# A change to a kernel

A Trainium2 kernel in raw Bass. Each change is traced through the code before it is run; then its result is given, and at the end why.

## The inputs

From the reference program:

~~~python
kernel_name = 'mk_seq_preln_d1_jaxref_r8_fe7940'
_drawn_inputs = setup_inputs
def setup_inputs(seed: int=0):
    np.random.seed(seed)
    _w = jnp.asarray
    def _L0_attn_setup():
        import jax, jax.numpy as jnp
        import numpy as np
        EMBED_DIM = 128
        NUM_HEADS = 16
        HEAD_DIM = EMBED_DIM // NUM_HEADS
        key = jax.random.key(seed)
        k1, k2, k3 = jax.random.split(key, 3)
        inputs = jax.random.normal(k1, (4, 256, EMBED_DIM), dtype=jnp.float32)
        rotation_params = jax.random.normal(k2, (NUM_HEADS, HEAD_DIM), dtype=jnp.float32)
        entangle_params = jax.random.normal(k3, (NUM_HEADS, HEAD_DIM), dtype=jnp.float32)
        return {'inputs': inputs, 'rotation_params': rotation_params, 'entangle_params': entangle_params}
    _L0_attn_in = _L0_attn_setup()
    def _L0_ffn_setup():
        import jax, jax.numpy as jnp
        import numpy as np
        def _bitlinear(x, w_latent):
            scale = jax.lax.stop_gradient(jnp.clip(jnp.mean(jnp.abs(w_latent), axis=1, keepdims=True), 1e-05, None))
            tern = jnp.clip(jnp.round(w_latent / scale), -1.0, 1.0)
            w = w_latent + jax.lax.stop_gradient(tern - w_latent)
            return x @ (w * scale).T
        key = jax.random.key(seed)
        ks = jax.random.split(key, 6)
        dim, hidden, rank = (128, 512, 16)
        B, S = (4, 512)
        x = jax.random.normal(ks[0], (B, S, dim), dtype=jnp.float32)
        w_fc = 0.02 * jax.random.normal(ks[1], (hidden, dim), dtype=jnp.float32)
        w_proj = 0.02 * jax.random.normal(ks[2], (dim, hidden), dtype=jnp.float32)
        u = 0.02 * jax.random.normal(ks[3], (hidden, rank), dtype=jnp.float32)
        v = 0.02 * jax.random.normal(ks[4], (rank, dim), dtype=jnp.float32)
        fast_b = jax.random.normal(ks[5], (rank, rank), dtype=jnp.float32)
        gate = jnp.float32(0.05)
        return {'x': x, 'fast_b': fast_b, 'w_fc': w_fc, 'w_proj': w_proj, 'u': u, 'v': v, 'gate': gate}
    _L0_ffn_in = _L0_ffn_setup()
    _d = {'L0_attn_inputs': _L0_attn_in['inputs'], 'L0_attn_rotation_params': _L0_attn_in['rotation_params'], 'L0_attn_entangle_params': _L0_attn_in['entangle_params'], 'L0_ffn_fast_b': _L0_ffn_in['fast_b'], 'L0_ffn_w_fc': _L0_ffn_in['w_fc'], 'L0_ffn_w_proj': _L0_ffn_in['w_proj'], 'L0_ffn_u': _L0_ffn_in['u'], 'L0_ffn_v': _L0_ffn_in['v'], 'L0_ffn_gate': _L0_ffn_in['gate']}
    _x0 = _d['L0_attn_inputs']
    _d['L0_attn_inputs'] = jax.random.normal(jax.random.fold_in(jax.random.key(seed), 1), (4, 1024, 128), dtype=_x0.dtype)
    del _x0
    return _d
def setup_inputs(seed=0):
    import zlib
    import numpy as np
    out = dict(_drawn_inputs(seed))
    spreads = {}
    factors = {'L0_ffn_fast_b': 8.0,
     'L0_ffn_w_fc': 5.756,
     'L0_ffn_w_proj': 4.62,
     'L0_ffn_u': 8.0,
     'L0_ffn_v': 8.0}
    for name, (base, spread) in spreads.items():
        noise = np.random.default_rng([zlib.crc32(name.encode()), seed]).standard_normal(out[name].shape)
        drawn = base * np.exp(spread * noise) if base else spread * noise
        out[name] = jnp.asarray(drawn.astype(out[name].dtype))
    for name, factor in factors.items():
        out[name] = (out[name] * factor).astype(out[name].dtype)
    return out
~~~

## The kernel

This version passes the check below.

~~~python
from contextlib import ExitStack
import concourse.bass as bass
from concourse import mybir
F32, BF16, I32 = mybir.dt.float32, mybir.dt.bfloat16, mybir.dt.int32
ACT = mybir.ActivationFunctionType
ALU = mybir.AluOpType
AX_X = mybir.AxisListType.X
B, T, C, H = 4, 1024, 128, 16
D = C // H
P = 128
TILES = T // P
HG = 4
GROUPS = B * H // HG
STEPS = GROUPS // 2
HALF = 512
PARTS = 6
ROWS = 6 * D
SROWS = ROWS + 3
VW = 32
HID, RANK = 512, 16
HC = HID // P
FT = 2
EPS = 1e-5
SHIFT_LIMIT = 40.0
MAGIC = float(0x5F3759DF)
WARM_UP = 24
SPLIT_TILES = 6
ST = SPLIT_TILES * P
BOUNDS = 1 + B * H
TAIL = TILES // 2
LAG = 4
def build(nc, x_in, rot, ent, fast_b, w_fc, w_proj, u_in, v_in, gate, out):
    q_dram = nc.dram_tensor("q_scratch", (C, 6, B * T), BF16, kind="Internal").ap()
    k_dram = nc.dram_tensor("k_scratch", (C, 6, B * T), BF16, kind="Internal").ap()
    shift_dram = nc.dram_tensor("shift_scratch", (B * H, 3, T), BF16, kind="Internal").ap()
    with ExitStack() as ctx:
        def sb(name, shape, dt=F32):
            return ctx.enter_context(nc.sbuf_tensor(name, shape, dt))
        def sem(name):
            return ctx.enter_context(nc.semaphore(name))
        psum = ctx.enter_context(nc.psum_tensor("psum", [P, 4096], F32))
        score_ps = [psum[:, 0:1024], psum[:, 1024:2048]]
        o_ps = psum[:, 2048:3072]
        aux_ps = psum[:, 3072:4096]
        X = sb("X", [P, B * TILES, C])
        XN = sb("XN", [P, B * TILES, C])
        staged = sb("staged", [P, SPLIT_TILES, C])
        split = sb("split", [P, PARTS, T], BF16)
        wx, rest_k, rest_q = (sb(n, [P, T]) for n in ("wx", "rest_k", "rest_q"))
        later = sb("later_split", [P, PARTS, ST], BF16)
        later_wx, later_k, later_q = (sb(n, [P, ST]) for n in ("later_wx", "later_rest_k", "later_rest_q"))
        bounds = sb("bounds", [P, BOUNDS])
        by_tile = sb("bounds_by_tile", [P, TILES, H])
        shift_rows = sb("shift_rows", [BOUNDS, 3, T], BF16)
        QT = [sb(f"QT{k}", [P, 2, T], BF16) for k in range(2)]
        KT = [sb(f"KT{k}", [P, 2, T], BF16) for k in range(2)]
        V = [sb(f"V{k}", [P, TILES, HG, VW]) for k in range(2)]
        E = sb("E", [P, 2, HG, T])
        o_sb = sb("o_sb", [P, T])
        att = sb("att", [P, TILES, HG, D])
        rden = sb("rden", [P, TILES, HG])
        bn = sb("bn", [P, B * TILES, 6])
        mv = sb("mv", [P, B * TILES, 2])
        var = sb("var", [P, B * TILES])
        rstd = sb("rstd", [P, B * TILES])
        nt = sb("nt", [P, B * TILES])
        nmr = sb("neg_mean_over_deviation", [P, B * TILES])
        fbn, fmv = sb("fbn", [P, FT, 6]), sb("fmv", [P, FT, 2])
        fvar, frstd, fnt = sb("fvar", [P, FT]), sb("frstd", [P, FT]), sb("fnt", [P, FT])
        fn = sb("fn", [P, FT, C])
        fT = sb("fT", [P, FT * P])
        relu = sb("relu", [P, HC, FT * P])
        relu2 = sb("relu2", [P, HC, FT * P])
        y = [sb(f"y{k}", [P, FT, C]) for k in range(2)]
        ident = sb("ident", [P, P])
        rot_c, ent_c, w_c = (sb(n, [P, 1]) for n in ("rot_c", "ent_c", "w_c"))
        rot_r, ent_r, w_r, wabs = (sb(n, [P, C]) for n in ("rot_r", "ent_r", "w_r", "w_abs"))
        credit = sb("credit", [P, 16])
        bmax = sb("bmax", [BOUNDS, 1])
        bneg = sb("bneg", [BOUNDS, 1])
        flag = sb("flag", [1, 1], I32)
        zrow = sb("zrow", [BOUNDS, T], BF16)
        weights = sb("weights", [P, 2, HID])
        wfc = weights[:, 0, :].rearrange("p (c n) -> p c n", c=HC)
        wpj = weights[:, 1, :]
        staged_w = sb("staged_weights", [P, HID])
        weights_T = sb("weights_T", [P, 2, HID])
        W1 = weights_T[:, 0, :]
        W2 = weights_T[:, 1, :].rearrange("p (c n) -> p c n", c=HC)
        wa, wb = sb("wa", [P, 512]), sb("wb", [P, 512])
        ws, wh = sb("ws", [P, HC]), sb("wh", [P, HC])
        wnh = sb("wnh", [P, HC])
        u_sb = sb("u_sb", [P, HC, RANK])
        v_sb = sb("v_sb", [RANK, C])
        fb_sb = sb("fb_sb", [RANK, RANK])
        fbT = sb("fbT", [RANK, RANK])
        fbv = sb("fbv", [RANK, C])
        uT = sb("uT", [RANK, HID])
        gate_c = sb("gate_c", [RANK, 1])
        low_rank = sb("low_rank", [P, HID])
        rmax = sb("rmax", [P, HG, TILES])
        nmax = sb("nmax", [HG * TILES, P])
        nres = sb("nres", [HG * TILES, P])
        nparts = sb("nparts", [HG * TILES, 3, P], BF16)
        s_x = [sem(f"s_x{b}") for b in range(B)]
        s_w = sem("s_weights_loaded")
        s_lw = sem("s_low_rank_weights_loaded")
        s_wc = sem("s_rot_ent_loaded")
        s_const = sem("s_constants")
        s_preset = sem("s_operands_preset")
        s_norm = sem("s_normed")
        s_xt = sem("s_x_transposed")
        s_split = sem("s_act_split")
        s_rest_k = sem("s_rest_k")
        s_rest_q = sem("s_rest_q")
        s_klow = sem("s_k_low_part")
        s_qlow = sem("s_q_low_part")
        s_parts = sem("s_parts_stored")
        s_stat = sem("s_statistics")
        s_sq = sem("s_squares")
        s_wsq = sem("s_weighted_squares")
        s_bt = sem("s_bounds_by_token")
        s_btt = sem("s_bounds_transposed")
        s_shr = sem("s_shift_rows")
        s_shift = sem("s_shift_stored")
        s_flag = sem("s_flag")
        s_lt = sem("s_low_rank_product")
        s_lr = sem("s_low_rank_copied")
        later_sems = [[sem(f"{m}_later_{n}") for n in ("staged", "transposed", "read", "split", "stored")]
                      for m in "sm"]
        s_qk = [sem(f"s_qk{k}") for k in range(2)]
        s_v = [sem(f"s_v{k}") for k in range(2)]
        s_S = sem("s_scores")
        s_E = sem("s_exps")
        s_pv = sem("s_pv")
        s_ev = sem("s_o_evacuated")
        s_to = sem("s_o_transposed")
        s_att = sem("s_attention_read")
        s_tail = sem("s_tail_products")
        s_tail_n = sem("s_tail_normed")
        s_tail_c = sem("s_tail_copied")
        s_tail_r = sem("s_tail_relu")
        s_tail_r2 = [sem(f"s_tail_relu2_{n}") for n in ("vector", "gpsimd")]
        s_tail_out = [sem(f"s_tail_out_stored{f}") for f in range(2)]
        s_wabs = sem("s_w_abs")
        s_tail_y = sem("s_tail_y")
        s_fTc = sem("s_ffn_transposed_copied")
        s_fn = sem("s_ffn_normed")
        s_fT = sem("s_ffn_transposed")
        s_fc = sem("s_ffn_hidden")
        s_relu = sem("s_ffn_relu")
        s_relu2 = sem("s_ffn_relu2")
        s_fp = sem("s_ffn_projected")
        s_y = sem("s_y")
        s_out = [sem(f"s_out_stored{k}") for k in range(2)]
        s_ws = sem("s_weights_staged")
        s_wt = sem("s_weights_transposed")
        s_wd = sem("s_weights_copied")
        c_pre, c_split, c_general, c_first, c_mid, c_weights, c_last, c_tail = (
            sem(f"c_{n}") for n in ("pre", "split", "general", "first", "mid", "weights", "last", "tail"))
        m_load = sem("m_operands_loaded")
        m_S = sem("m_scores")
        m_max = sem("m_max")
        m_t = sem("m_max_transposed")
        m_parts = sem("m_max_parts")
        m_store = sem("m_shift_stored")
        def load_parts(sp, group, k, done):
            for r in range(2):
                for dst, src in ((QT[k], q_dram), (KT[k], k_dram)):
                    heads = src.rearrange("(x r d) t n -> r x d t n", r=2, d=D)[r]
                    sp.dma_start(dst[64 * r:64 * r + ROWS, :, :],
                                 heads[bass.ds(2 * (group % 4), 2), :, :, bass.ds(T * (group // 4), T)]
                                 .rearrange("x d t n -> (d t) x n")).then_inc(done, 16)
        def load_shifts(sp, group, k, done):
            for r in range(2):
                rows = 64 * r + ROWS
                sp.dma_start(QT[k][rows:rows + 3, :, :],
                             shift_dram.rearrange("(x r) p n -> r p x n", r=2)[r, :, bass.ds(2 * group, 2), :]).then_inc(done, 16)
        PARTS_LOADED = 4 * 16
        LOADED = 6 * 16
        def out_rows(chunk):
            return out.rearrange("b t c -> (b t) c")[bass.ds(chunk * (FT * P), FT * P), :].rearrange("(t p) c -> p t c", p=P)
        def store_parts(sp, parts, tokens, done):
            q, x, n = parts[:, 0:3, :], parts[:, 3:6, :], parts.shape[2]
            sp.dma_start(k_dram[:, 0:3, tokens], x[:, 0:1, :].to_broadcast([P, 3, n])).then_inc(done, 16)
            sp.dma_start(k_dram[:, 3:5, tokens], x[:, 1:2, :].to_broadcast([P, 2, n])).then_inc(done, 16)
            sp.dma_start(k_dram[:, 5:6, tokens], x[:, 2:3, :]).then_inc(done, 16)
            sp.dma_start(q_dram[:, 0:3, tokens], q).then_inc(done, 16)
            sp.dma_start(q_dram[:, 3:5, tokens], q[:, 0:2, :]).then_inc(done, 16)
            sp.dma_start(q_dram[:, 5:6, tokens], q[:, 0:1, :]).then_inc(done, 16)
        def stage_later(pool, i, sems):
            is_staged, transposed = sems[0], sems[1]
            pool.wait_ge(transposed, i + 1)
            nc.gpsimd.tensor_copy(staged[:, :, :], XN[:, bass.ds(TILES + SPLIT_TILES * i, SPLIT_TILES), :]).then_inc(is_staged, 1)
        def transpose_later(pe, i, sems):
            is_staged, transposed = sems[0], sems[1]
            pe.wait_ge(is_staged, i + 1)
            for t in range(SPLIT_TILES):
                last = nc.tensor.transpose(aux_ps[:, P * t:P * (t + 1)], staged[:, t, :], ident[:, :])
            last.then_inc(transposed, 1)
        def split_later(dve, chain, i, sems):
            _, transposed, read, is_split, stored = sems
            x = aux_ps[:, 0:ST]
            dve.wait_ge(stored, 16 * PARTS * i + 16)
            dve.wait_ge(transposed, i + 2)
            chain.then(nc.vector.tensor_copy(later[:, 3, :], x))
            chain.link(nc.vector.tensor_scalar(later_wx[:, :], x, w_c[:, 0:1], None, ALU.mult))
            nc.vector.tensor_tensor(out=later_k[:, :], in0=x, in1=later[:, 3, :], op=ALU.subtract).then_inc(read, 1)
            chain.link(nc.vector.tensor_copy(later[:, 0, :], later_wx[:, :]))
            chain.then(nc.vector.tensor_tensor(out=later_q[:, :], in0=later_wx[:, :], in1=later[:, 0, :], op=ALU.subtract))
            dve.wait_ge(read, i + 2)
            chain.link(nc.vector.tensor_copy(later[:, 4, :], later_k[:, :]))
            chain.then(nc.vector.tensor_copy(later[:, 1, :], later_q[:, :]))
            chain.link(nc.vector.tensor_tensor(out=later[:, 5, :], in0=later_k[:, :], in1=later[:, 4, :], op=ALU.subtract))
            nc.vector.tensor_tensor(out=later[:, 2, :], in0=later_q[:, :], in1=later[:, 1, :],
                                    op=ALU.subtract).then_inc(is_split, 1)
        SPLIT_LINKS = 7
        def store_later(sp, i, sems):
            is_split, stored = sems[3], sems[4]
            sp.wait_ge(is_split, i + 1)
            store_parts(sp, later, bass.ds(T + ST * i, ST), stored)
        main_later, general_later = later_sems
        LATER = (B - 1) * TILES // SPLIT_TILES
        assert LATER == LAG
        block = ctx.enter_context(nc.Block())
        def squares(b):
            return E[:, 0, b, :].rearrange("p (t c) -> p t c", c=C)
        def weighted(b):
            return E[:, 1, b, :].rearrange("p (t c) -> p t c", c=C)
        tail_r = E[:, 0, :, :].rearrange("p h (u n) -> p (h u) n", n=HALF)
        tail_r2 = E[:, 1, :, :].rearrange("p h (u n) -> p (h u) n", n=HALF)
        tail_fn = XN[:, 0:TILES, :]
        tail_y = XN[:, TILES:2 * TILES, :]
        tail_fT = o_sb[:, :].rearrange("p (f n) -> p f n", f=2)
        def tail_t(f):
            return aux_ps[:, HALF * f:HALF * (f + 1)]
        def tail_h(f, c):
            return psum[:, 2048 * f + HALF * c:2048 * f + HALF * (c + 1)]
        def square_tail(engine, ops, n):
            engine.wait_ge(s_tail_r, n + 1)
            ops.tensor_tensor(out=tail_r2[:, n, :], in0=tail_r[:, n, :], in1=tail_r[:, n, :],
                              op=ALU.mult).then_inc(s_tail_r2[n % 2], 1)
        @block.sync
        def _(sp):
            for b in range(B):
                sp.dma_start(X[:, TILES * b:TILES * (b + 1), :],
                             x_in[b].rearrange("(t p) c -> p t c", p=P)).then_inc(s_x[b], 16)
                if b == 0:
                    sp.dma_start(rot_c[:, :], rot.rearrange("h (d o) -> (h d) o", o=1)).then_inc(s_wc, 16)
                    sp.dma_start(ent_c[:, :], ent.rearrange("h (d o) -> (h d) o", o=1)).then_inc(s_wc, 16)
                    for row, src in ((rot_r, rot), (ent_r, ent)):
                        sp.dma_start(row[:, :], src.rearrange("(a h) d -> a (h d)", a=1).to_broadcast([P, C])).then_inc(s_wc, 16)
                    sp.dma_start(u_sb[:, :, :], u_in.rearrange("(t p) r -> p t r", p=P)).then_inc(s_lw, 16)
                    sp.dma_start(v_sb[:, :], v_in).then_inc(s_lw, 16)
                    sp.dma_start(fb_sb[:, :], fast_b).then_inc(s_lw, 16)
                    sp.dma_start(gate_c[:, :], gate.rearrange("(a b) -> a b", a=1).to_broadcast([RANK, 1])).then_inc(s_lw, 16)
            sp.dma_start(wfc, w_fc.rearrange("(t p) c -> p t c", p=P)).then_inc(s_w, 16)
            sp.dma_start(wpj, w_proj).then_inc(s_w, 16)
            sp.wait_ge(s_split, 4)
            sp.wait_ge(s_klow, 1)
            sp.wait_ge(s_split, 5)
            sp.wait_ge(s_qlow, 1)
            store_parts(sp, split, slice(0, T), s_parts)
            sp.wait_ge(s_parts, 16 * PARTS)
            sp.wait_ge(s_preset, 1)
            for k in range(2):
                load_parts(sp, k, k, s_qk[k])
            sp.wait_ge(s_shr, 1)
            sp.dma_start(shift_dram, shift_rows[1:BOUNDS, :, :]).then_inc(s_shift, 16)
            sp.wait_ge(s_shift, 16)
            sp.wait_ge(s_flag, 1)
            general = sp.value_load(flag[0:1, 0:1], min_val=0, max_val=1)
            with sp.If(general == 1):
                with sp.Fori(0, LATER) as i:
                    store_later(sp, i, general_later)
                sp.wait_ge(general_later[4], 16 * PARTS * LATER + 16)
                with sp.Fori(0, GROUPS) as g:
                    sp.wait_ge(m_store, 16 * HG * g + 64)
                    load_parts(sp, g, 0, m_load)
                    sp.wait_ge(m_parts, g + 1)
                    for h in range(HG):
                        sp.dma_start(
                            shift_dram[bass.ds(HG * g + h, 1), :, :].rearrange("h p (t n) -> (h t) p n", n=P),
                            nparts[TILES * h:TILES * (h + 1), :, :]).then_inc(m_store, 16)
                sp.wait_ge(m_store, 16 * HG * GROUPS + 64)
                load_parts(sp, 0, 0, m_load)
            for k in range(2):
                load_shifts(sp, k, k, s_qk[k])
            def next_load(s, k):
                sp.wait_ge(s_S, 64 * s + 32 * k - 32)
                load_parts(sp, 2 * s + k, k, s_qk[k])
                load_shifts(sp, 2 * s + k, k, s_qk[k])
            def store(chunk, k):
                sp.wait_ge(s_y, chunk + 1)
                sp.dma_start(out_rows(chunk), y[k][:, :, :]).then_inc(s_out[k], 16)
            with sp.Fori(0, LATER // 2) as s:
                for k in range(2):
                    store_later(sp, 2 * s + k, main_later)
                    sp.wait_ge(main_later[4], 16 * PARTS * (2 * s + k) + 16 * PARTS + 16)
                    next_load(s + 1, k)
            with sp.Fori(3, STEPS) as s:
                for k in range(2):
                    next_load(s, k)
                    store(2 * s + k - 6, k)
            for k in range(2):
                store(2 * STEPS + k - 6, k)
            for f in range(2):
                sp.wait_ge(s_tail_y, f + 1)
                first = (B - 1) * TILES + TAIL * f
                sp.dma_start(out.rearrange("b t c -> (b t) c")[P * first:P * (first + TAIL), :]
                             .rearrange("(t p) c -> p t c", p=P), tail_y[:, TAIL * f:TAIL * (f + 1), :]).then_inc(s_tail_out[f], 16)
            for k in range(2):
                sp.wait_ge(s_out[k], 16 + 16 * (GROUPS - LAG) // 2)
                sp.wait_ge(s_tail_out[k], 16)
        @block.gpsimd
        def _(pool):
            nc.gpsimd.memset(ident[:, :], 0.0).then_inc(s_const, 1)
            pool.wait_ge(s_const, 1)
            nc.gpsimd.affine_select(out=ident[:, :], in_=ident[:, :], compare_op=ALU.not_equal, fill=1.0,
                                    base=0, pattern=[[-1, P]], channel_multiplier=1).then_inc(s_const, 1)
            for k in range(2):
                last = nc.gpsimd.memset(KT[k][:, :, :], 1.0)
            last.then_inc(s_preset, 1)
            nc.gpsimd.memset(zrow[:, :], 0.0)
            nc.gpsimd.memset(shift_rows[:, :, :], 0.0).then_inc(s_preset, 1)
            nc.gpsimd.memset(V[0][:, :, :, :], 0.0)
            nc.gpsimd.memset(V[1][:, :, :, :], 0.0).then_inc(s_v[1], 1)
            pool.wait_ge(s_v[1], 1)
            nc.gpsimd.memset(V[0][:, :, :, D:D + 1], 1.0)
            nc.gpsimd.memset(V[1][:, :, :, D:D + 1], 1.0).then_inc(s_v[1], 1)
            def weight_squares(b):
                pool.wait_ge(s_sq, b + 1)
                if b == 0:
                    pool.wait_ge(s_wabs, 1)
                nc.gpsimd.tensor_tensor(
                    out=weighted(b), in0=squares(b),
                    in1=wabs[:, :].rearrange("p (o c) -> p o c", o=1).to_broadcast([P, TILES, C]),
                    op=ALU.mult).then_inc(s_wsq, 1)
            pool.wait_ge(s_split, 3)
            nc.gpsimd.tensor_tensor(out=rest_q[:, :], in0=wx[:, :], in1=split[:, 0, :],
                                    op=ALU.subtract).then_inc(s_rest_q, 1)
            pool.wait_ge(s_split, 5)
            nc.gpsimd.tensor_tensor(out=split[:, 2, :], in0=rest_q[:, :], in1=split[:, 1, :],
                                    op=ALU.subtract).then_inc(s_qlow, 1)
            for b in range(B):
                weight_squares(b)
            pool.wait_ge(s_flag, 1)
            general = pool.value_load(flag[0:1, 0:1], min_val=0, max_val=1)
            with pool.If(general == 1):
                pool.wait_ge(s_norm, B)
                with pool.Fori(0, LATER) as i:
                    stage_later(pool, i, general_later)
                pool.wait_ge(general_later[1], LATER + 1)
            def values(step, k):
                nc.gpsimd.tensor_copy(
                    V[k][:, :, :, 0:D],
                    XN[:, bass.ds(TILES * (step // 2), TILES), bass.ds(64 * (step % 2) + 32 * k, HG * D)]
                    .rearrange("p t (h d) -> p t h d", d=D)).then_inc(s_v[k], 1)
            def square(chunk):
                pool.wait_ge(s_relu, chunk + 1)
                nc.gpsimd.tensor_tensor(out=relu2[:, :, :], in0=relu[:, :, :], in1=relu[:, :, :],
                                        op=ALU.mult).then_inc(s_relu2, 1)
            pool.wait_ge(s_norm, B)
            values(0, 0)
            values(0, 1)
            with pool.Fori(0, LATER // 2) as s:
                for k in range(2):
                    stage_later(pool, 2 * s + k, main_later)
                    if k == 1:
                        pool.wait_ge(s_wd, s + 1)
                        nc.gpsimd.tensor_copy(staged_w[:, :], weights[:, bass.ds(s, 1), :].rearrange("p o n -> p (o n)")).then_inc(s_ws, 1)
                    pool.wait_ge(s_pv, 32 * s + 16 * k + 16)
                    values(s + 1, k)
            with pool.Fori(2, STEPS - 1) as s:
                for k in range(2):
                    square(2 * s + k - LAG)
                    pool.wait_ge(s_pv, 32 * s + 16 * k + 16)
                    values(s + 1, k)
            for k in range(2):
                square(2 * STEPS - 2 + k - LAG)
            for c in range(1, 2 * HC, 2):
                square_tail(pool, nc.gpsimd, c)
        @block.scalar
        def _(act):
            act.wait_ge(s_lt, 1)
            nc.scalar.copy(fbT[:, :], o_ps[0:RANK, 0:RANK])
            nc.scalar.copy(uT[:, :], o_ps[0:RANK, HALF:2 * HALF]).then_inc(s_lr, 1)
            act.wait_ge(s_lt, 2)
            act.wait_ge(s_lw, 64)
            nc.scalar.activation(fbv[:, :], aux_ps[0:RANK, 0:C], ACT.Copy, scale=gate_c[:, 0:1]).then_inc(s_lr, 1)
            act.wait_ge(s_lt, 3)
            nc.scalar.copy(low_rank[:, :], o_ps[:, 0:HID]).then_inc(s_lr, 1)
            xT = score_ps[0]
            act.wait_ge(s_xt, 1)
            nc.scalar.copy(split[:, 3, :], xT).then_inc(s_split, 1)
            act.wait_ge(s_wabs, 1)
            nc.scalar.activation(wx[:, :], xT, ACT.Copy, scale=w_c[:, 0:1]).then_inc(s_split, 1)
            act.wait_ge(s_split, 2)
            nc.scalar.copy(split[:, 0, :], wx[:, :]).then_inc(s_split, 1)
            act.wait_ge(s_rest_k, 1)
            nc.scalar.copy(split[:, 4, :], rest_k[:, :]).then_inc(s_split, 1)
            act.wait_ge(s_rest_q, 1)
            nc.scalar.copy(split[:, 1, :], rest_q[:, :]).then_inc(s_split, 1)
            nc.scalar.activation(squares(0), XN[:, 0:TILES, :], ACT.Square).then_inc(s_sq, 1)
            act.wait_ge(s_stat, 1)
            for b in range(1, B):
                for t in range(TILES):
                    n = TILES * b + t
                    last = nc.scalar.activation(squares(b)[:, t, :], X[:, n, :], ACT.Square,
                                                bias=nmr[:, n:n + 1], scale=rstd[:, n:n + 1])
                last.then_inc(s_sq, 1)
            act.wait_ge(s_bt, 1)
            with act.Fori(0, GROUPS) as g:
                for n in range(TILES * HG):
                    jt, h = n // HG, n % HG
                    act.wait_ge(s_S, 32 * g + n + 1)
                    nc.scalar.activation(E[:, jt % 2, h, :], score_ps[n % 2], ACT.Exp).then_inc(s_E, 1)
            for f in range(2):
                act.wait_ge(s_tail, f + 1)
                nc.scalar.copy(tail_fT[:, f, :], tail_t(f)).then_inc(s_tail_c, 1)
            for n in range(2 * HC):
                act.wait_ge(s_tail, n + 3)
                nc.scalar.activation(tail_r[:, n, :], tail_h(n // HC, n % HC), ACT.Relu).then_inc(s_tail_r, 1)
        @block.tensor
        def _(pe):
            pe.wait_ge(s_const, 2)
            pe.wait_ge(s_lw, 64)
            nc.tensor.transpose(o_ps[0:RANK, 0:RANK], fb_sb[:, :], ident[0:RANK, 0:RANK])
            for c in range(HC):
                last = nc.tensor.transpose(o_ps[0:RANK, HALF + P * c:HALF + P * (c + 1)], u_sb[:, c, :], ident[:, :])
            last.then_inc(s_lt, 1)
            pe.wait_ge(s_lr, 1)
            nc.tensor.matmul(aux_ps[0:RANK, 0:C], fbT[:, :], v_sb[:, :], start=True, stop=True).then_inc(s_lt, 1)
            pe.wait_ge(s_lr, 2)
            nc.tensor.matmul(o_ps[:, 0:HID], fbv[:, :], uT[:, :], start=True, stop=True).then_inc(s_lt, 1)
            pe.wait_ge(s_norm, 1)
            for t in range(TILES):
                last = nc.tensor.transpose(score_ps[0][:, P * t:P * (t + 1)], XN[:, t, :], ident[:, :])
            last.then_inc(s_xt, 1)
            pe.wait_ge(s_bt, 1)
            nc.tensor.transpose(aux_ps[0:BOUNDS, 0:P], bounds[:, :], ident[:, :]).then_inc(s_btt, 1)
            pe.wait_ge(s_flag, 1)
            general = pe.value_load(flag[0:1, 0:1], min_val=0, max_val=1)
            def score(k, jt, h, ps, left, right, rows):
                r = h % 2
                for half in range(2):
                    last = nc.tensor.matmul(
                        ps[:, HALF * half:HALF * (half + 1)],
                        left[k][64 * r:64 * r + rows, h // 2, P * jt:P * (jt + 1)],
                        right[k][64 * r:64 * r + rows, h // 2, HALF * half:HALF * (half + 1)],
                        start=True, stop=True, tile_position=(64 * r, 0))
                return last
            with pe.If(general == 1):
                with pe.Fori(0, LATER) as i:
                    pe.wait_ge(general_later[2], i + 1)
                    transpose_later(pe, i, general_later)
                with pe.Fori(0, GROUPS) as g:
                    pe.wait_ge(m_load, PARTS_LOADED * (g + 1))
                    for n in range(HG * TILES):
                        h, it = n // TILES, n % TILES
                        pe.wait_ge(m_max, 32 * g + n + 1)
                        score(0, it, h, score_ps[n % 2], QT, KT, ROWS).then_inc(m_S, 1)
                    pe.wait_ge(m_max, 32 * g + 34)
                    nc.tensor.transpose(aux_ps[0:HG * TILES, 0:P], rmax[:, :, :].rearrange("p h t -> p (h t)"),
                                        ident[:, :]).then_inc(m_t, 1)
                pe.wait_ge(m_load, PARTS_LOADED * (GROUPS + 1))
            def unit(k, n):
                score(k, n // HG, n % HG, score_ps[n % 2], KT, QT, SROWS).then_inc(s_S, 1)
            def pv(k, jt, half):
                for h in range(HG):
                    last = nc.tensor.matmul(
                        o_ps[VW * h:VW * (h + 1), HALF * half:HALF * (half + 1)], V[k][:, jt, h, :],
                        E[:, jt % 2, h, HALF * half:HALF * (half + 1)],
                        start=(jt == 0), stop=(jt == TILES - 1), tile_position=(0, VW * h))
                last.then_inc(s_pv, 1)
            def ffn_transpose(chunk):
                pe.wait_ge(s_fn, chunk + 1)
                for t in range(FT):
                    last = nc.tensor.transpose(aux_ps[:, P * t:P * (t + 1)], fn[:, t, :], ident[:, :])
                last.then_inc(s_fT, 1)
            def ffn_hidden(chunk, c):
                if c == 0:
                    pe.wait_ge(s_fTc, chunk + 1)
                last = nc.tensor.matmul(aux_ps[:, FT * P * c:FT * P * (c + 1)], W1[:, P * c:P * (c + 1)],
                                        fT[:, :], start=True, stop=True)
                if c == HC - 1:
                    last.then_inc(s_fc, 1)
            def ffn_project(chunk, t):
                if t == 0:
                    pe.wait_ge(s_relu2, chunk + 1)
                for c in range(HC):
                    last = nc.tensor.matmul(aux_ps[:, P * t:P * (t + 1)], relu2[:, c, P * t:P * (t + 1)],
                                            W2[:, c, :], start=(c == 0), stop=(c == HC - 1))
                if t == FT - 1:
                    last.then_inc(s_fp, 1)
            def group(s, k, ffn, last_group=False):
                g = 2 * s + k
                chunk = g - LAG
                for jt in range(TILES):
                    if jt == 0:
                        pe.wait_ge(s_v[k], s + (1 if k == 0 else 3))
                        pe.wait_ge(s_ev, 2 * g + 2)
                    for half in range(2):
                        n = HG * (jt + 1) + 2 * half
                        pv(k, jt, half)
                        for m in (n + 2, n + 3):
                            if m < 32:
                                pe.wait_ge(s_E, 32 * g + m - 1)
                                unit(k, m)
                            elif not last_group:
                                if m == 32:
                                    pe.wait_ge(s_qk[1 - k], LOADED * (s + 1 + k))
                                pe.wait_ge(s_E, 32 * g + m - 1)
                                unit(1 - k, m - 32)
                            elif half == 1 or m > 32:
                                pe.wait_ge(s_E, 32 * g + 32)
                        if ffn:
                            if (jt, half) == (1, 0):
                                pe.wait_ge(s_att, g + 1)
                                ffn_transpose(chunk)
                            if jt in (2, 3):
                                ffn_hidden(chunk, 2 * (jt - 2) + half)
                            if jt == 5:
                                ffn_project(chunk, half)
                        elif (jt, half) == (1, 0):
                            pe.wait_ge(s_att, g + 1)
                            transpose_later(pe, g, main_later)
                        elif (k, jt, half) == (1, 6, 0):
                            pe.wait_ge(main_later[2], g + 2)
                            pe.wait_ge(s_ws, s + 1)
                            for c in range(HC):
                                last = nc.tensor.transpose(aux_ps[:, P * c:P * (c + 1)], staged_w[:, P * c:P * (c + 1)], ident[:, :])
                            last.then_inc(s_wt, 1)
                if ffn:
                    pe.wait_ge(s_y, chunk + 1)
                elif k == 0:
                    pe.wait_ge(main_later[2], g + 2)
                else:
                    pe.wait_ge(s_wd, s + 2)
                for t in range(TILES):
                    if t % 4 == 0:
                        pe.wait_ge(s_ev, 2 * g + 3 + t // 4)
                    last = nc.tensor.transpose(aux_ps[:, P * t:P * (t + 1)], o_sb[:, P * t:P * (t + 1)], ident[:, :])
                last.then_inc(s_to, 1)
            for n in range(WARM_UP):
                nc.tensor.matmul(o_ps[:, 0:HALF], split[:, 3, 0:P], split[:, 3, 0:HALF], start=True, stop=True)
            pe.wait_ge(s_qk[0], LOADED)
            for n in range(6):
                if n >= 2:
                    for _ in range(2):
                        nc.tensor.matmul(o_ps[:, 0:HALF], split[:, 3, 0:P], split[:, 3, 0:HALF], start=True, stop=True)
                    pe.wait_ge(s_E, n - 1)
                unit(0, n)
            with pe.Fori(0, 2) as s:
                for k in range(2):
                    group(s, k, False)
            with pe.Fori(2, STEPS - 1) as s:
                for k in range(2):
                    group(s, k, True)
            group(STEPS - 1, 0, True)
            group(STEPS - 1, 1, True, last_group=True)
            for f in range(2):
                pe.wait_ge(s_tail_n, f + 1)
                for t in range(TAIL):
                    last = nc.tensor.transpose(tail_t(f)[:, P * t:P * (t + 1)], tail_fn[:, TAIL * f + t, :], ident[:, :])
                last.then_inc(s_tail, 1)
            for f in range(2):
                pe.wait_ge(s_tail_c, 2)
                for c in range(HC):
                    nc.tensor.matmul(tail_h(f, c), W1[:, P * c:P * (c + 1)], tail_fT[:, f, :],
                                     start=True, stop=True).then_inc(s_tail, 1)
            for f in range(2):
                pe.wait_ge(s_tail_r2[0], 2 * f + 2)
                pe.wait_ge(s_tail_r2[1], 2 * f + 2)
                for t in range(TAIL):
                    for c in range(HC):
                        last = nc.tensor.matmul(tail_h(f, 0)[:, P * t:P * (t + 1)], tail_r2[:, HC * f + c, P * t:P * (t + 1)],
                                                W2[:, c, :], start=(c == 0), stop=(c == HC - 1))
                last.then_inc(s_tail, 1)
        class Chain:
            def __init__(self, dve, done, before=0):
                self.dve, self.done, self.before, self.n = dve, done, before, 0
            def then(self, ins):
                ins.then_inc(self.done, 1)
                self.n += 1
            def ready(self):
                self.dve.wait_ge(self.done, self.before + self.n)
            def link(self, ins):
                self.then(ins)
                self.ready()
        def layernorm_rstd(dve, ch, mvs, v, r, t):
            ch.link(nc.vector.tensor_scalar(v, mvs[:, :, 1:2].rearrange("p t o -> p (t o)"), EPS, None, ALU.add))
            ch.link(nc.vector.tensor_scalar(t.bitcast(I32), v.bitcast(I32), 1, None, ALU.logical_shift_right))
            ch.link(nc.vector.tensor_scalar(r.bitcast(I32), t.bitcast(I32), -1.0, MAGIC, ALU.mult, ALU.add))
            for _ in range(3):
                ch.link(nc.vector.scalar_tensor_tensor(out=t, in0=r, scalar=-0.5, in1=r, op0=ALU.mult, op1=ALU.mult))
                ch.link(nc.vector.tensor_tensor(out=t, in0=t, in1=v, op=ALU.mult))
                ch.link(nc.vector.scalar_tensor_tensor(out=r, in0=t, scalar=1.5, in1=r, op0=ALU.add, op1=ALU.mult))
        RSQRT_LINKS = 12
        @block.vector
        def _(dve):
            ch = Chain(dve, c_pre)
            for i, (done, n) in enumerate(((m_max, 2), (m_store, 64), (s_ev, 2), (s_att, 1), (s_out[0], 16), (s_out[1], 16),
                                           (main_later[1], 1), (main_later[2], 1), (main_later[4], 16),
                                           (general_later[1], 1), (general_later[2], 1), (general_later[4], 16))):
                nc.vector.memset(credit[:, i:i + 1], 0.0).then_inc(done, n)
            def statistics(b):
                dve.wait_ge(s_x[b], 16)
                for t in range(TILES * b, TILES * (b + 1)):
                    ch.then(nc.vector.bn_stats(bn[:, t, :], X[:, t, :]))
                ch.ready()
                for t in range(TILES * b, TILES * (b + 1)):
                    ch.then(nc.vector.bn_aggr(mv[:, t, :], bn[:, t, :]))
            def rstds(b0, b1):
                ch.ready()
                tiles = slice(TILES * b0, TILES * b1)
                layernorm_rstd(dve, ch, mv[:, tiles, :], var[:, tiles], rstd[:, tiles], nt[:, tiles])
            def norm(b):
                for t in range(TILES * b, TILES * (b + 1)):
                    last = nc.vector.tensor_scalar(XN[:, t, :], X[:, t, :], mv[:, t, 0:1], rstd[:, t:t + 1],
                                                   ALU.subtract, ALU.mult)
                last.then_inc(s_norm, 1)
            def bound(b):
                dve.wait_ge(s_wsq, b + 1)
                ch.link(nc.vector.tensor_reduce(by_tile[:, :, :], weighted(b).rearrange("p t (h d) -> p t h d", d=D), AX_X, ALU.add))
                ch.link(nc.vector.tensor_reduce(bounds[:, 1 + H * b:1 + H * (b + 1)],
                                                by_tile[:, :, :].rearrange("p t h -> p h t"), AX_X, ALU.max))
            statistics(0)
            rstds(0, 1)
            norm(0)
            dve.wait_ge(s_wc, 64)
            ch.then(nc.vector.scalar_tensor_tensor(out=w_c[:, :], in0=rot_c[:, :], scalar=float(D) ** -0.5,
                                                   in1=ent_c[:, :], op0=ALU.mult, op1=ALU.mult))
            ch.link(nc.vector.scalar_tensor_tensor(out=w_r[:, :], in0=rot_r[:, :], scalar=float(D) ** -0.5,
                                                   in1=ent_r[:, :], op0=ALU.mult, op1=ALU.mult))
            nc.vector.scalar_tensor_tensor(out=wabs[:, :], in0=w_r[:, :], scalar=-1.0, in1=w_r[:, :],
                                           op0=ALU.mult, op1=ALU.max).then_inc(s_wabs, 1)
            statistics(1)
            dve.wait_ge(s_split, 2)
            nc.vector.tensor_tensor(out=rest_k[:, :], in0=score_ps[0], in1=split[:, 3, :], op=ALU.subtract).then_inc(s_rest_k, 1)
            statistics(2)
            dve.wait_ge(s_split, 4)
            nc.vector.tensor_tensor(out=split[:, 5, :], in0=rest_k[:, :], in1=split[:, 4, :], op=ALU.subtract).then_inc(s_klow, 1)
            statistics(3)
            rstds(1, B)
            nc.vector.scalar_tensor_tensor(out=nmr[:, TILES:], in0=mv[:, TILES:, 0:1].rearrange("p t o -> p (t o)"),
                                           scalar=-1.0, in1=rstd[:, TILES:], op0=ALU.mult, op1=ALU.mult).then_inc(s_stat, 1)
            for b in range(B):
                bound(b)
            nc.vector.tensor_reduce(bounds[:, 0:1], bounds[:, 1:BOUNDS], AX_X, ALU.max).then_inc(s_bt, 1)
            dve.wait_ge(s_btt, 1)
            ch.link(nc.vector.tensor_reduce(bmax[:, :], aux_ps[0:BOUNDS, 0:P], AX_X, ALU.max))
            nc.vector.tensor_scalar(flag[:, :], bmax[0:1, :], SHIFT_LIMIT, None, ALU.is_gt).then_inc(s_flag, 1)
            ch.link(nc.vector.tensor_scalar(bneg[:, :], bmax[:, :], -1.01, -1e-3, ALU.mult, ALU.add))
            dve.wait_ge(s_preset, 2)
            nc.vector.tensor_scalar(shift_rows[:, 0, :], zrow[:, :], bneg[:, 0:1], None, ALU.add).then_inc(s_shr, 1)
            dve.wait_ge(s_flag, 1)
            general = dve.value_load(flag[0:1, 0:1], min_val=0, max_val=1)
            for b in range(1, B):
                norm(b)
            with dve.If(general == 1):
                with dve.Fori(0, LATER) as i:
                    chain = Chain(dve, c_split, SPLIT_LINKS * i)
                    split_later(dve, chain, i, general_later)
                    assert chain.n == SPLIT_LINKS
                with dve.Fori(0, GROUPS) as g:
                    for n in range(HG * TILES):
                        dve.wait_ge(m_S, 32 * g + n + 1)
                        nc.vector.tensor_reduce(rmax[:, n // TILES, n % TILES:n % TILES + 1], score_ps[n % 2],
                                                AX_X, ALU.max).then_inc(m_max, 1)
                    gc = Chain(dve, c_general, 5 * g)
                    dve.wait_ge(m_t, g + 1)
                    gc.link(nc.vector.tensor_scalar(nmax[:, :], aux_ps[0:HG * TILES, 0:P], -1.0, None, ALU.mult))
                    gc.link(nc.vector.tensor_copy(nparts[:, 0, :], nmax[:, :]))
                    gc.link(nc.vector.tensor_tensor(out=nres[:, :], in0=nmax[:, :], in1=nparts[:, 0, :], op=ALU.subtract))
                    gc.link(nc.vector.tensor_copy(nparts[:, 1, :], nres[:, :]))
                    gc.link(nc.vector.tensor_tensor(out=nmax[:, :], in0=nres[:, :], in1=nparts[:, 1, :], op=ALU.subtract))
                    nc.vector.tensor_copy(nparts[:, 2, :], nmax[:, :]).then_inc(m_parts, 1)
            wc = Chain(dve, c_weights)
            dve.wait_ge(s_w, 32)
            def ternary(w, rows, width):
                a = wa[:, :].rearrange("p (t c) -> p t c", t=rows)
                m = wb[:, :].rearrange("p (t c) -> p t c", t=rows)
                def wide(x):
                    return x[:, 0:rows].rearrange("p (t o) -> p t o", o=1).to_broadcast([P, rows, width])
                wc.link(nc.vector.tensor_reduce(ws[:, 0:rows], w, AX_X, ALU.add, apply_absolute_value=True))
                wc.link(nc.vector.tensor_scalar(ws[:, 0:rows], ws[:, 0:rows], 1.0 / width, EPS, ALU.mult, ALU.max))
                wc.then(nc.vector.tensor_scalar(wh[:, 0:rows], ws[:, 0:rows], 0.5, None, ALU.mult))
                wc.link(nc.vector.tensor_scalar(wnh[:, 0:rows], ws[:, 0:rows], -0.5, None, ALU.mult))
                wc.then(nc.vector.tensor_tensor(out=a, in0=w, in1=wide(wh), op=ALU.is_gt))
                wc.link(nc.vector.tensor_tensor(out=m, in0=w, in1=wide(wnh), op=ALU.is_lt))
                wc.link(nc.vector.tensor_tensor(out=a, in0=a, in1=m, op=ALU.subtract))
                wc.link(nc.vector.tensor_tensor(out=m, in0=a, in1=w, op=ALU.subtract))
                wc.link(nc.vector.tensor_tensor(out=a, in0=m, in1=w, op=ALU.add))
                wc.link(nc.vector.tensor_tensor(out=w, in0=a, in1=wide(ws), op=ALU.mult))
            ternary(wfc, HC, C)
            ternary(wpj.rearrange("p (t c) -> p t c", t=1), 1, HID)
            nc.vector.memset(wh[:, :], 0.0).then_inc(s_wd, 1)
            def finish_group(chain, s, k):
                g = 2 * s + k
                for half in range(2):
                    dve.wait_ge(s_pv, 16 * g + 15 + half)
                    nc.vector.tensor_copy(o_sb[:, HALF * half:HALF * (half + 1)],
                                          o_ps[:, HALF * half:HALF * (half + 1)]).then_inc(s_ev, 1)
                dve.wait_ge(s_to, g + 1)
                heads = aux_ps.rearrange("p (t h v) -> p t h v", t=TILES, h=HG)
                chain.link(nc.vector.reciprocal(rden[:, :, :], heads[:, :, :, D:D + 1].rearrange("p t h o -> p t (h o)")))
                nc.vector.tensor_tensor(
                    out=att[:, :, :, :].rearrange("p t h d -> p (t h) d"),
                    in0=aux_ps.rearrange("p (th v) -> p th v", v=VW)[:, :, 0:D],
                    in1=rden[:, :, :].rearrange("p t (h o) -> p (t h) o", o=1).to_broadcast([P, TILES * HG, D]),
                    op=ALU.mult).then_inc(s_att, 1)
                dve.wait_ge(s_att, g + 2)
                xs = X[:, bass.ds(TILES * (s // 2), TILES), bass.ds(64 * (s % 2) + 32 * k, HG * D)]
                chain.link(nc.vector.tensor_tensor(out=xs, in0=xs, in1=att[:, :, :, :].rearrange("p t h d -> p t (h d)"),
                                                   op=ALU.add))
            FINISH_LINKS = 2
            def ffn(chain, pair, k):
                chunk = 2 * pair + k
                def tile(t):
                    return X[:, bass.ds(FT * chunk + t, 1), :].rearrange("p t c -> p (t c)")
                for t in range(FT):
                    chain.then(nc.vector.bn_stats(fbn[:, t, :], tile(t)))
                chain.ready()
                chain.then(nc.vector.memset(fnt[:, :], 0.0))
                for t in range(FT):
                    chain.then(nc.vector.bn_aggr(fmv[:, t, :], fbn[:, t, :]))
                chain.ready()
                layernorm_rstd(dve, chain, fmv, fvar[:, :], frstd[:, :], fnt[:, :])
                for t in range(FT):
                    last = nc.vector.tensor_scalar(fn[:, t, :], tile(t), fmv[:, t, 0:1], frstd[:, t:t + 1],
                                                   ALU.subtract, ALU.mult)
                last.then_inc(s_fn, 1)
                dve.wait_ge(s_fT, chunk + 1)
                nc.vector.tensor_copy(fT[:, :], aux_ps[:, 0:FT * P]).then_inc(s_fTc, 1)
                dve.wait_ge(s_fc, chunk + 1)
                nc.vector.tensor_scalar(relu[:, :, :].rearrange("p c n -> p (c n)"), aux_ps, 0.0, None,
                                        ALU.max).then_inc(s_relu, 1)
                dve.wait_ge(s_fp, chunk + 1)
                dve.wait_ge(s_out[k], 16 * pair + 16)
                nc.vector.tensor_tensor(
                    out=y[k][:, :, :], in0=aux_ps[:, 0:FT * P].rearrange("p (t c) -> p t c", c=C),
                    in1=X[:, bass.ds(FT * chunk, FT), :], op=ALU.add).then_inc(s_y, 1)
            FFN_LINKS = 2 * FT + RSQRT_LINKS + 1
            each = SPLIT_LINKS + FINISH_LINKS
            with dve.Fori(0, LATER // 2) as s:
                for k in range(2):
                    chain = Chain(dve, c_first, each * (2 * s + k))
                    split_later(dve, chain, 2 * s + k, main_later)
                    if k == 1:
                        dve.wait_ge(s_wt, s + 1)
                        nc.vector.tensor_copy(weights_T[:, bass.ds(s, 1), :].rearrange("p o n -> p (o n)"),
                                              aux_ps[:, 0:HID]).then_inc(s_wd, 1)
                    finish_group(chain, s, k)
            dve.wait_ge(s_wd, 3)
            dve.wait_ge(s_lr, 3)
            nc.vector.tensor_tensor(out=W1, in0=W1, in1=low_rank[:, :], op=ALU.add)
            each = FINISH_LINKS + FFN_LINKS
            with dve.Fori(2, STEPS - 1) as s:
                for k in range(2):
                    chain = Chain(dve, c_mid, each * (2 * s + k - LAG))
                    ffn(chain, s - LAG // 2, k)
                    finish_group(chain, s, k)
                    assert chain.n == each
            chain = Chain(dve, c_last)
            for k in range(2):
                ffn(chain, STEPS - 1 - LAG // 2, k)
                finish_group(chain, STEPS - 1, k)
            first, tc = (B - 1) * TILES, Chain(dve, c_tail)
            for t in range(TILES):
                tc.then(nc.vector.bn_stats(bn[:, t, :], X[:, first + t, :]))
            tc.ready()
            tc.then(nc.vector.memset(nt[:, 0:TILES], 0.0))
            for t in range(TILES):
                tc.then(nc.vector.bn_aggr(mv[:, t, :], bn[:, t, :]))
            tc.ready()
            layernorm_rstd(dve, tc, mv[:, 0:TILES, :], var[:, 0:TILES], rstd[:, 0:TILES], nt[:, 0:TILES])
            for t in range(TILES):
                last = nc.vector.tensor_scalar(tail_fn[:, t, :], X[:, first + t, :], mv[:, t, 0:1], rstd[:, t:t + 1],
                                               ALU.subtract, ALU.mult)
                if t % TAIL == TAIL - 1:
                    last.then_inc(s_tail_n, 1)
            for n in range(0, 2 * HC, 2):
                square_tail(dve, nc.vector, n)
            for f in range(2):
                dve.wait_ge(s_tail, 3 + 2 * HC + f)
                nc.vector.tensor_tensor(
                    out=tail_y[:, TAIL * f:TAIL * (f + 1), :], in0=tail_h(f, 0).rearrange("p (t c) -> p t c", c=C),
                    in1=X[:, first + TAIL * f:first + TAIL * (f + 1), :], op=ALU.add).then_inc(s_tail_y, 1)
_INS = ["L0_attn_inputs", "L0_attn_rotation_params", "L0_attn_entangle_params", "L0_ffn_fast_b",
        "L0_ffn_w_fc", "L0_ffn_w_proj", "L0_ffn_u", "L0_ffn_v", "L0_ffn_gate"]
def kernel(**inputs):
    import numpy as _np
    import concourse.bacc as _bacc
    from concourse import mybir as _mybir
    from concourse.bass_utils import run_bass_kernel_spmd as _run
    nc = _bacc.Bacc("TRN2", target_bir_lowering=False, num_devices=1)
    arrays, args = {}, []
    for name in _INS:
        a = _np.ascontiguousarray(inputs[name])
        a = a.reshape(1) if a.ndim == 0 else a
        arrays[f"in_{name}_dram"] = a
        args.append(nc.dram_tensor(f"in_{name}_dram", a.shape, _mybir.dt.from_np(a.dtype), kind="ExternalInput").ap())
    args.append(nc.dram_tensor("out_0_dram", (B, T, C), _mybir.dt.float32, kind="ExternalOutput").ap())
    build(nc, *args)
    r = _run(nc, [arrays], core_ids=[0])
    return r.results[0]["out_0_dram"]
~~~

## The check

Each version is built for the chip and then run in the instruction-level simulator with its race detector on. The run must end, and the outputs must be finite and agree with the reference within bounds. A version can fail by a data race, a semaphore race, a deadlock, NaN or inf, wrong values, a read of memory that it has not written, or a refusal by the build. The simulator fills memory that was never written with NaN and refuses most reads of bytes that still belong to an earlier tile. The race detector takes semaphore waits and drains, with what follows from them, as order. Queue order serves between TensorE's matmuls and transposes, except in the row-tile case below; on another engine it does not order a compute instruction's write after an earlier compute instruction's read, whatever the distance. It also counts as data races, when nothing orders them, two engines on one PSUM bank and 32-partition quadrant, reads included; two matmuls from different row tiles of one tiling mode into one bank and quadrant; and two Pool instructions in which different Q7 cores both read or both write the same 16 partitions, the cores being counted from each operand's start partition. A wait on an engine's compute instruction covers its earlier compute instructions. Most reads of SBUF or PSUM bytes last written under another tensor's name are refused, padding included.

## Change 1, to the kernel above

~~~diff
--- before.py
+++ after.py
@@ -12,6 +12,7 @@
 HG = 4
 GROUPS = B * H // HG
 STEPS = GROUPS // 2
+QUARTER = 256
 HALF = 512
 PARTS = 6
 ROWS = 6 * D
@@ -466,13 +467,15 @@
                 pe.wait_ge(m_load, PARTS_LOADED * (GROUPS + 1))
             def unit(k, n):
                 score(k, n // HG, n % HG, score_ps[n % 2], KT, QT, SROWS).then_inc(s_S, 1)
-            def pv(k, jt, half):
+            def pv(k, jt, quarter):
+                cols = slice(QUARTER * quarter, QUARTER * (quarter + 1))
                 for h in range(HG):
                     last = nc.tensor.matmul(
-                        o_ps[VW * h:VW * (h + 1), HALF * half:HALF * (half + 1)], V[k][:, jt, h, :],
-                        E[:, jt % 2, h, HALF * half:HALF * (half + 1)],
-                        start=(jt == 0), stop=(jt == TILES - 1), tile_position=(0, VW * h))
-                last.then_inc(s_pv, 1)
+                        o_ps[VW * h:VW * (h + 1), cols], V[k][:, jt, h, :], E[:, jt % 2, h, cols],
+                        start=(jt == 0 and quarter % 2 == 0),
+                        stop=(jt == TILES - 1 and quarter % 2 == 1), tile_position=(0, VW * h))
+                if quarter % 2 == 1:
+                    last.then_inc(s_pv, 1)
             def ffn_transpose(chunk):
                 pe.wait_ge(s_fn, chunk + 1)
                 for t in range(FT):
@@ -502,8 +505,8 @@
                         pe.wait_ge(s_ev, 2 * g + 2)
                     for half in range(2):
                         n = HG * (jt + 1) + 2 * half
-                        pv(k, jt, half)
                         for m in (n + 2, n + 3):
+                            pv(k, jt, m - HG * (jt + 1) - 2)
                             if m < 32:
                                 pe.wait_ge(s_E, 32 * g + m - 1)
                                 unit(k, m)
~~~

### Trace

1. Hunks in order.
   - Hunk 1 adds the constant `QUARTER = 256`. No buffer is touched.
   - Hunk 2 rewrites `pv(k, jt, half)` as `pv(k, jt, quarter)`. The output becomes 256 columns of `o_ps` (PSUM columns 2048 to 3071, banks 4 and 5), and the moving operand 256 columns of `E[:, jt % 2, h, :]`. `start` is limited to even quarters and `stop` to odd ones. `s_pv` is raised only on odd quarters.
   - Hunk 3 moves the call in `group` into the `for m` loop, before each `unit`, with index `m - HG * (jt + 1) - 2`.

2. Index arithmetic. `n = HG * (jt + 1) + 2 * half` and m is n+2 or n+3, so the index is `2 * half` or `2 * half + 1`. Half 0 gives quarters 0 and 1, half 1 gives 2 and 3. All 1024 columns are covered once per jt, at jt=0, jt=4 and jt=7 alike. The call stands before the `if m < 32` chain, so it also runs for m of 32 and above and in the last group. Coverage closes.

3. Operands. Each matmul has K=128, M=32 and N=256 fp32, at column tile (0, 32h), with output partitions 32h to 32h+31. Quarters 0 and 1 write columns 2048 to 2559, which is bank 4; quarters 2 and 3 write bank 5. No output crosses a bank, and N is below 512. Legal.

4. Does dropping `start` on quarters 1 and 3 leave stale partial sums? The Trainium skill's PSUM page states that a `first_mm` matmul clears the written bits of the whole 2 KiB bank on the quadrants it writes, and that a later matmul without it overwrites where the bit is clear. For jt=0, h=0: quarter 0 clears bank 4 in quadrant 0 and sets bits for columns 0 to 255. Quarter 1 finds 256 to 511 clear and overwrites. At jt=1 all bits are set and both quarters add. Heads 1 to 3 sit in their own quadrants. Bank 5 does the same with quarters 2 and 3. The second quarter of a bank never clears the first one's bits, since its `start` is False. Between quarters, `unit` writes only `score_ps` (banks 0 to 3), so the bits of banks 4 and 5 stay. Accumulation closes.

5. Count of `s_pv`. Quarters 1 and 3 each raise it once, so there are 2 per jt and 16 per group. `finish_group` waits for `16 * g + 15 + half`. Value 15 arrives with quarter 1 of jt=7, which finishes bank 4; value 16 with quarter 3, which finishes bank 5. While VectorE reads bank 4, TensorE works on bank 5. Pool waits for `32 * s + 16 * k + 16`, the end of group 2s+k, before overwriting `V[k]`. These all close.

6. Are the E columns ready when quarter 0 of a new jt reads them? Prologue units end at n=5 after `pe.wait_ge(s_E, n - 1)`, value 4, so exps 0 to 3 are done before jt=0. For jt=1, the last wait in jt=0 is at m=9: `s_E` at 8, so exps 4 to 7 are done. In the middle, jt=4 follows m=21 with a wait for 20, covering exps 16 to 19. The last group's jt=7 follows m=32 and 33, which wait for `32 * g + 32`. Reads after writes close.

7. Is E free when ScalarE overwrites it? ScalarE runs `act.wait_ge(s_S, 32 * g + n + 1)` and then `nc.scalar.activation(E[:, jt % 2, h, :], score_ps[n % 2], ACT.Exp)`. That writes all 1024 columns of one head. It has no wait on `s_pv`, so its only protection against TensorE reads is that the required `unit` was issued after the reads of that slot.
   - Take g=0, jt=0, half=1: n=6 and m is 8, then 9.
   - Before the change the order was `pv(k, 0, 1)`, `unit(k, 8)`, `unit(k, 9)`. The increment of unit 8 came after every read of `E[:, 0, 0, :]`.
   - Now the order is quarter 2, wait `s_E` at 7, `unit(k, 8)`, quarter 3, wait `s_E` at 8, `unit(k, 9)`.
   - Unit 8 brings `s_S` to 9. Exp 8 has jt 2, h 0, so it writes `E[:, 0, 0, :]` and waits for exactly 9.
   - Quarter 3 of jt=0 reads `E[:, 0, 0, 768:1024]`, and is issued after unit 8.

8. Could another semaphore order quarter 3's read before exp 8? ScalarE follows exp 7 in its own queue, and exp 7 depends on unit 7, issued in half 0 after quarter 1. Unit 8's increment covers TensorE instructions up to unit 8 only. Unit 9 would cover quarter 3, but it gates exp 9, the next write. The wait for `s_E` at 8 is met by exp 7 and comes after quarter 3. No chain joins quarter 3 to exp 8. The read of `E[:, 0, 0, 768:1024]` on TensorE and its overwrite on ScalarE are unordered. That is a data race.

9. The other positions. In half 0, m=6 and m=7 of jt=0 write `E[:, 1, 2, :]` and `E[:, 1, 3, :]`, while quarters 0 and 1 read slot 0; no overlap. In half 1, m=9 writes head 1 of slot 0, and unit 9 follows quarter 3, so that one is ordered. Only the first m of half 1 is exposed. It recurs at jt=4 (m=24, `E[:, 0, 0, :]`) and at jt=6 (m=32, the next group's unit 0, also slot 0). At jt=7, m=36 is the next group's unit 4, whose exp writes `E[:, 1, 0, :]` while quarter 3 of jt=7 reads slot 1. Only the last group's jt=6 and jt=7 are free of it, as no unit follows there.

10. Score banks. Units still alternate `score_ps[0]` and `score_ps[1]`, each after the exp two earlier. The `pv` between them uses banks 4 and 5, so no new bank conflict arises. The `aux_ps` steps still follow both quarters of the half, with their waits unchanged. No wait cycle is added: quarters 1 and 3 now stand behind the wait of their half's first m, but that wait (`s_E`, and `s_qk` at m=32) does not depend on them.

11. Would it show as values first? Exp 8 also has to follow exp 7 on ScalarE, and unit 9 waits for exp 7, so quarter 3 may well read the old data in practice and give right numbers. The missing order exists on every schedule, however, from the first group's jt=0. The flags, counts and shapes all close, so the forecast is that the race detector reports TensorE's read of E against ScalarE's write.

Verdict before the run: it fails with a data race (chance of passing: 4 in 100).

### Result

The version failed with a data race.

~~~text
RaceCondition: Single-core race (core 0)
WRITE(E) without proper synchronization with prior op READ(E) which is PE instruction #79, but this WRITE is only synchronized with PE instructions through #78.
Prior Instruction I-1228 :  PE Matmult out=[dt.float32@psum_set+2816:[[4096, 32], [1, 256]]] in=[dt.float32@E_set+768:[[8192, 128], [1, 256]], dt.float32@V0_set:[[1024, 128], [1, 32]]] start_tensor_calc=False stop_tensor_calc=False tile_size=(128, 32) tile_position=(0, 0) 
Current Instruction I-786 : ACT Activation wait:S[s_scores]>=R[Activation_tmp_783] out=[dt.float32@E_set:[[8192, 128], [1, 1024]]] in=[dt.float32@psum_set:[[4096, 128], [1, 1024]], 0, 1, 0] func=ActivationFunctionType.Exp  update:S[s_exps]++1
~~~

## Trying a fix

Step 7 found it: `E_set+768` at `psum_set+2816` is head 0 of quarter 3, PE instruction #79; the Exp's `s_scores` wait covers PE only through #78. Both half-1 quarters must precede that half's first unit; half 0 writes the other slot and can stay interleaved.

~~~diff
--- before.py
+++ after.py
@@ -506,6 +506,10 @@
                     for half in range(2):
                         n = HG * (jt + 1) + 2 * half
+                        if half == 1:
+                            pv(k, jt, 2)
+                            pv(k, jt, 3)
                         for m in (n + 2, n + 3):
-                            pv(k, jt, m - HG * (jt + 1) - 2)
+                            if half == 0:
+                                pv(k, jt, m - n - 2)
                             if m < 32:
                                 pe.wait_ge(s_E, 32 * g + m - 1)
~~~

Every unit whose exp overwrites the slot being read now follows quarter 3, at jt=0 through the handover to the next group. Half 0 keeps a unit between quarters 0 and 1. Each jt still runs four quarters and raises `s_pv` twice, and the `start` flags keep their order within each bank. The remaining risk is that `stop` now falls only on quarters 1 and 3, a point which the failed run never reached. Chance of passing: 93 in 100.

The patched version passed the check.

The run confirms the order for `E` and raises nothing against the `stop` flags; the patched version was not run on a chip. The patch cures the fault, giving up the interleaving in half 1. The cause's "must precede" asks too much: quarter 2 already did, and of quarter 3 only the head 0 matmul needs it, since unit 9 covers head 1. Moving that matmul alone, or an `s_pv` wait before the exp, are other places to mend; neither was run.

## Why change 1 failed

The rule is the check's own: ScalarE may overwrite bytes only after the TensorE read of them is ordered by a semaphore wait or a drain. The exps wait on `s_S` and not on `s_pv`, so a unit's increment has to come after the last read of the bytes that its exp overwrites. In the passing kernel the whole `pv(k, jt, half)` preceded both units of its half.

The order is missing on a chip as well. Whether quarter 3 would lose bytes there depends on timing; not run.

The trace in hindsight. Steps 7 and 8 decided it, and they hold. The accumulation flags of step 4 and the counts of step 5 raised no complaint before this race. The patched version keeps the same `pv` and ran through. Step 11's remark that quarter 3 "may well read the old data in practice" is a timing guess and stays open.

To carry over. When a block of an engine's compute reads is split and interleaved with compute instructions of the same engine whose increments release the next writer of that buffer, check for each increment that every read of the bytes it frees is issued before it, the last piece included, or is ordered before the write by another wait or a drain.
